# A change to a kernel

A Trainium2 kernel in raw Bass. Each change is traced through the code before it is run; then its result is given, and at the end why.

## The inputs

From the reference program:

~~~python
kernel_name = 'mk_gnn_ffn_d1_gnn_r32_a14cb3'
~~~

The reference program's inputs, by name, type and shape:

~~~text
x: float32 [3125, 256]
src: int32 [50000]
dst: int32 [50000]
edge_attr_194: float32 [50000, 194]
L0_gnn_Wq1: float32 [256, 256]
L0_gnn_bq1: float32 [256]
L0_gnn_Wk1: float32 [256, 256]
L0_gnn_bk1: float32 [256]
L0_gnn_Wv1: float32 [256, 256]
L0_gnn_bv1: float32 [256]
L0_gnn_We1: float32 [194, 256]
L0_gnn_Ws1: float32 [256, 256]
L0_gnn_bs1: float32 [256]
L0_gnn_Wq2: float32 [256, 256]
L0_gnn_bq2: float32 [256]
L0_gnn_Wk2: float32 [256, 256]
L0_gnn_bk2: float32 [256]
L0_gnn_Wv2: float32 [256, 256]
L0_gnn_bv2: float32 [256]
L0_gnn_We2: float32 [194, 256]
L0_gnn_Ws2: float32 [256, 256]
L0_gnn_bs2: float32 [256]
L0_ffn_Wg: float32 [256, 8]
L0_ffn_bg: float32 [8]
L0_ffn_W1: float32 [8, 256, 512]
L0_ffn_b1: float32 [8, 512]
L0_ffn_W2: float32 [8, 512, 256]
L0_ffn_b2: float32 [8, 256]
~~~

## The kernel

This version passes the check below. Parts that the changes do not touch are left out, as marked.

~~~python
from contextlib import ExitStack
import numpy as np
import concourse.bass as bass
from concourse import mybir
from concourse.alu_op_type import AluOpType as ALU
P = 128
N, D, H, C = 3125, 256, 4, 64
NB = -(-N // P)
NP = NB * P
E_REAL, ED = 50000, 194
T = 392
EDGES = T * P
WIN = P // 2
NW = -(-N // WIN)
# ... lines 15 to 20 stand in the diff
EDH, EDR = ED // 2, 7 * (P // 8)
HW = C + 1
ROW = H * HW + H
MAXAT = H * HW
KAT, VAT = 8, 8 + D
SLOT = VAT + D
NULL = S * WIN
CH, CR = 4, T // 4
XN, XH = 8, 512
# ... lines 30 to 41 left out
U32 = mybir.dt.uint32
ds = bass.ds
class Chain:
    def __init__(self, eng, sem, passed=None):
        self.eng, self.sem, self.passed, self.base, self.n = eng, sem, passed, 0, 0
    def after(self, ins, alone=False):
        ins.then_inc(self.sem, 1)
        self.n += 1
        if alone:
            wait_alone(self.eng, self.sem, self.base + self.n, self.passed)
        else:
            self.eng.wait_ge(self.sem, self.base + self.n)
def wait_alone(eng, sem, value, passed):
    eng.wait_ge(sem, value)
    eng.sem_inc(passed, 1)
def kernel_program(nc, a):
    with ExitStack() as ctx:
        dram = lambda name, shape: nc.dram_tensor(name, shape, F32, kind="Internal").ap()
        tables = {"kv": dram("kv_table", (NP, 2 * D)), "skip": dram("skip_table", (NP, D)),
                  "part": dram("partials", (NULL + 1 + T, ROW))}
        scratch = lambda name, shape, dt: nc.dram_tensor(name, shape, dt, kind="Internal").ap()
        tables.update(local=scratch("local_dst", (S, P), BF16), flags=scratch("new_flags", (S, 2 * P), BF16),
# ... lines 64 to 73 stand in the diff
        k.update(q=flags("q", [P, 2 * NB, D]), dst_col=flags("dst_col", [P, S]),
                 last_col=flags("last_col", [P, S]), src_col=flags("src_col", [P, S], U32),
                 flags=flags("flags", [4 * G, HALVES, 2, P], BF16), slots=flags("slots", [1, 2, S], I32),
                 at_n=flags("at_n", [P, WIN]), own_n=flags("own_n", [P, 1]),
                 dlb=flags("dlb", [P, T], I32), dlc=flags("dlc", [CR, CH], I32), node=flags("node", [P, NB]),
# ... lines 79 to 82 left out
        loads = edges.enter_context(EdgeLoads(nc, a, tables, k, 2))
        with ExitStack() as ahead:
            early = lambda name, shape: ahead.enter_context(nc.sbuf_tensor(name, shape, F32))
# ... lines 86 to 92 left out
        edge_pass(nc, a, tables, k, 2, loads)
        edges.close()
        k.update(x1=keep("x1", [P, NB, D]), scratch=keep("scratch", [P, NB, D]),
                 w1=keep("w1", [P, XN, 2, XH]), w2=keep("w2", [P, XN, HC, D]), b1=keep("b1", [P, XN, XH]),
                 b2=keep("b2", [P, XN, D]))
# ... lines 98 to 104 stand in the diff
        experts(nc, a, tables, k, s_wx)
def expert_weights(a, k):
    w = []
    for e in range(XN):
# ... lines 109 to 120 left out
    def sem(name):
        mine.append(nc.alloc_semaphore(prefix + name))
        return mine[-1]
    return sem
class EdgeLoads:
    def __init__(self, nc, a, tables, k, layer):
        self.nc, self.a, self.tables, self.k, self.layer = nc, a, tables, k, layer
        self.ctx = ExitStack()
    def __enter__(self):
        nm = f"e{self.layer}_"
        sb = lambda name, shape, dt=F32: self.ctx.enter_context(self.nc.sbuf_tensor(nm + name, shape, dt))
# ... lines 132 to 141 stand in the diff
        return self.ctx.__exit__(*failure)
    def column(self, u, i, p):
        return u * G + i * PAIRS + p
    def columns(self, u):
        return slice(u * G, (u + 1) * G) if isinstance(u, int) else ds(u * G, G)
    def tiles_of(self, u, p):
        return self.nc.values_load_multi_w_load_instructions(
            self.k["slots"][0:1, 0, self.columns(u)].rearrange("o (i q) -> o i q", i=2)[:, :, p],
            engines=(mybir.EngineType.SP,), min_val=0, max_val=T - 1,
            skip_runtime_bounds_check_because="slot_rows counts at most T begins, less one, and not below 0")[1]
    def rows_of_nodes(self, sp, u, par):
# ... lines 153 to 160 stand in the diff
                         self.a["ft"][ds(t, 1)].rearrange("o r c e -> r (o c) e")).then_inc(self.s_ft[par][p], 16)
    def first_group(self, sp, p):
        if p == 0:
            sp.dma_start(self.we[:], self.a[f"we{self.layer}"]).then_inc(self.s_w, 16)
            self.rows_of_nodes(sp, 0, 0)
        self.features(sp, 0, 0, p)
def setup_and_first(nc, a, tables, k, loads):
    with ExitStack() as ctx:
        sb = lambda name, shape, dt=F32: ctx.enter_context(nc.sbuf_tensor("su_" + name, shape, dt))
        sem = lambda name: ctx.enter_context(nc.semaphore("su_" + name))
# ... lines 171 to 192 left out
        s_last, s_pool, s_v, s_ended, s_idx, s_counted, s_cum, s_null, s_nulled, s_ppassed = (
            sem(n) for n in ("lastLoaded", "pool", "vec", "ended", "idx", "counted", "cum", "null", "nulled", "ppassed"))
        s_slot, s_slots, s_slotrows, s_cut, s_spill, s_back, s_turnA, s_copied, s_turnB, s_source = (
            sem(n) for n in ("slot", "slots", "slotRows", "cut", "spilled", "reloaded", "turnA", "copied", "turnB",
# ... lines 197 to 203 stand in the diff
            sp.dma_start(dfb[:], a["dst_first"][None, :].to_broadcast([P, T])).then_inc(s_last, 16)
            sp.dma_start(dlb[:], a["dst_last"][None, :].to_broadcast([P, T])).then_inc(s_last, 16)
            sp.dma_start(dlc[:], a["dst_last_cols"]).then_inc(s_last, 16)
        def spill(sp):
            sp.wait_ge(s_slots, 1)
            by_row = lambda table: table.rearrange("(r c) x -> r c x", c=SC)
            sp.dma_start(tables["slots"][0].rearrange("(r c) -> r c", c=SC), t_u[:]).then_inc(s_spill, 16)
            sp.dma_start(tables["slots"][1].rearrange("(r c) -> r c", c=SC), w_i[:]).then_inc(s_spill, 16)
            sp.wait_ge(s_cut, CUT)
            sp.dma_start(by_row(tables["local"]), in_win16[:]).then_inc(s_spill, 16)
            sp.dma_start(by_row(tables["flags"]), fresh[:].rearrange("r c w e -> r c (w e)")).then_inc(s_spill, 16)
            sp.wait_ge(s_null, 2)
            sp.dma_start(tables["part"][NULL:NULL + 1], null[:]).then_inc(s_nulled, 16)
        def reload(sp):
            sp.wait_ge(s_spill, 64)
            sp.dma_start(k["slots"][:], tables["slots"][None]).then_inc(s_back, 16)
            for h in range(H):
                sp.dma_start(k["flags"][h * G:(h + 1) * G].rearrange("g u w e -> g u (w e)"),
                             tables["flags"].rearrange("(u g) e -> g u e", g=G)).then_inc(s_back, 16)
# ... lines 223 to 228 left out
        def pool_work(pool):
            c = Chain(pool, s_pool)
            iota = lambda out, pattern, base, ch: c.after(nc.gpsimd.iota(
                out, pattern=pattern, base=base, channel_multiplier=ch, allow_small_or_imprecise_dtypes=True))
# ... lines 233 to 239 left out
            c.after(nc.gpsimd.affine_select(out=k["ident"][:], in_=k["ident"][:], compare_op=ALU.not_equal,
                                            fill=1.0, base=0, pattern=[[-1, P]], channel_multiplier=1))
            c.after(nc.gpsimd.memset(k["chain_mask"][:], 1.0))
            c.after(nc.gpsimd.affine_select(out=k["chain_mask"][:], in_=k["chain_mask"][:],
                                            compare_op=ALU.is_ge, fill=0.0, base=0,
                                            pattern=[[-CR, CH], [1, T]], channel_multiplier=-1))
            wait_alone(pool, s_slots, 1, s_ppassed)
            rows = lambda t: t.rearrange("(t e) -> t e", e=P)
            for i in range(SC):
                for out, table in ((dsts, a["dst"]), (srcs, a["src"])):
# ... lines 250 to 258 stand in the diff
            c.after(nc.gpsimd.memset(wrap[:], 0.0))
            c.after(nc.gpsimd.affine_select(out=wrap[:], in_=wrap[:], compare_op=ALU.not_equal, fill=1.0,
                                            base=-(P - 1), pattern=[[-1, P]], channel_multiplier=1))
# ... lines 262 to 268 stand in the diff
                pool.wait_ge(s_counted, j - 1)
            nc.gpsimd.tensor_copy(idx[:, s:s + 1], tile[:, at(j)]).then_inc(s_idx, 1)
            wait_alone(pool, s_idx, j + 1, s_ppassed)
            nc.gpsimd.indirect_dma_start(inside[:, s], None, a["dst"].rearrange("(t e) -> t e", e=P),
                                         bass.IndirectOffsetOnAxis(idx[:, s:s + 1], 0)).then_inc(s_rows[s], 16)
        def slot_rows(v, c):
# ... lines 275 to 285 left out
            v.wait_ge(s_slot, SC)
# ... lines 287 to 291 left out
        def cut_slots(v):
            c = Chain(v, s_cut)
            v.wait_ge(s_slots, 1)
            v.wait_ge(s_slotrows, 16 * 2 * SC)
# ... lines 296 to 308 left out
        def vector_start(v):
            c = Chain(v, s_v)
            slot_rows(v, c)
            nc.vector.memset(null[:, 0:MAXAT], 0.0).then_inc(s_null, 1)
            nc.vector.memset(null[:, MAXAT:ROW], LOW).then_inc(s_null, 1)
# ... lines 314 to 337 left out
        def vector_turned(v, c, part_no):
# ... lines 339 to 342 left out
            else:
                v.wait_ge(s_turnB, 1)
                nc.vector.tensor_copy(by_slot(k["src_col"]), in_order(ps_b)).then_inc(s_source, 1)
# ... lines 346 to 357 left out
                    tr = nc.tensor.transpose(out[:, i * SR:(i + 1) * SR], rows[:, i], k["ident"][0:SR, 0:SR])
# ... lines 359 to 371 left out
def each(eng, step, n=NB, ring=2, peel=1):
# ... lines 373 to 379 left out
def later(j, ring=2):
# ... lines 381 to 389 left out
def node_blocks(nc, a, tables, k, kind, loads, beside=None):
    gather, norm = kind == "middle", kind == "first"
    with ExitStack() as ctx:
        sb = lambda name, shape, dt=F32: ctx.enter_context(nc.sbuf_tensor(kind + "_" + name, shape, dt))
        sem = lambda name: ctx.enter_context(nc.semaphore(kind + "_" + name))
# ... lines 395 to 400 left out
        s_passed, s_ppassed = sem("passed"), sem("ppassed")
# ... lines 402 to 430 left out
        def _(sp):
# ... lines 432 to 440 left out
            def store(j, s):
# ... lines 442 to 452 left out
                for t, c0, c1 in (("kv", 0, 2 * D), ("skip", 3 * D, 4 * D)):
                    sp.dma_start(rows_of(tables[t], j), outs[:, s, c0:c1]).then_inc(s_st[s], 16)
# ... lines 455 to 465 left out
        def _(pool):
            if beside:
                beside["pool_work"](pool)
            def part_rows(j, s):
                if later(j):
                    pool.wait_ge(s_vec, j * FRONT - (2 * FRONT - 2))
                col = slice(j, j + 1) if isinstance(j, int) else ds(j, 1)
                nc.gpsimd.tensor_copy(idx[:, s], k["rows"][:, col].rearrange("p o r -> p (o r)")
                                      ).then_inc(s_idx, 1)
                wait_alone(pool, s_idx, j + 1, s_ppassed)
                for r in range(2):
                    nc.gpsimd.indirect_dma_start(
                        part[:, s, r], None, tables["part"],
                        bass.IndirectOffsetOnAxis(idx[:, s, r:r + 1], 0)).then_inc(s_part[s], 16)
            def add_x(j, s):
# ... lines 481 to 483 left out
                wait_alone(pool, s_out, j + 1, s_ppassed)
# ... lines 485 to 498 left out
        def _(v):
# ... lines 500 to 564 left out
        def _(act):
# ... lines 566 to 590 left out
        def _(te):
            def turn(j, s):
# ... lines 593 to 595 left out
                nc.tensor.transpose(ps_turn[:, s, 0:P], z[:, s, 0:P], k["ident"][:])
                nc.tensor.transpose(ps_turn[:, s, P:D], z[:, s, P:D], k["ident"][:]).then_inc(s_turn, 1)
# ... lines 598 to 628 left out
def edge_pass(nc, a, tables, k, layer, loads):
    with ExitStack() as ctx:
        nm = f"e{layer}_"
        sb = lambda name, shape, dt=F32: ctx.enter_context(nc.sbuf_tensor(nm + name, shape, dt))
        sem = semaphores(nc, ctx, nm)
        ps = lambda name, shape: ctx.enter_context(nc.psum_tensor(nm + name, shape, F32))
        ps_e, ps_q = ps("ps_e", [P, 2, 2, D]), ps("ps_q", [P, 2, 512])
        ps_s = ps("ps_s", [P, 2, 512])
        ps_l, ps_m = ps("ps_l", [P, 512]), ps("ps_m", [P, 512])
        we, ft, si, drow = loads.we, loads.ft, loads.si, loads.drow
# ... lines 639 to 645 stand in the diff
        seg = sb("seg", [P, 2, G, WIN])
        res = sb("res", [P, 2, PAIRS, ROW])
        s_e, s_q, s_ee, s_prod, s_lg, s_lT, s_scan, s_mT, s_diff, s_w8, s_seg, s_hotT, s_wv, s_sum, s_res, s_max, s_mcol = (
# ... lines 649 to 666 stand in the diff
            return isinstance(u, int) and u < n
        def pair_slot(par, p):
            return (PAIRS * par + p) % 2
        def half_rows(i):
# ... lines 671 to 678 stand in the diff
            return nc.values_load_multi_w_load_instructions(
                k["slots"][0:1, 1, col], engines=(eng,), min_val=0, max_val=NW - 1,
                skip_runtime_bounds_check_because="a slot less its tile is at least 0 and below NW by slot_rows")[1][0]
        def group(ap, u):
            return ap[:, u * G:(u + 1) * G] if isinstance(u, int) else ap[:, ds(u * G, G)]
        @block.sync
        def _(sp):
            def store(u, par, p):
                sp.wait_ge(s_res, u * PAIRS + (p + 1))
# ... lines 688 to 699 stand in the diff
                    if has_c and p:
                        store(u - 1, 1 - par, p - 1)
                    elif has_c and not early(u, 2):
                        store(u - 2, par, PAIRS - 1)
            stages(sp, stage)
            store(HALVES - 1, 1, PAIRS - 1)
            for i in range(2):
# ... lines 707 to 725 stand in the diff
            te.wait_ge(s_w, 16)
            def features(u, par, half2, p):
                pair = u * PAIRS + p
                te.wait_ge(s_ft[par][p], half2 * 32 + 32)
# ... lines 730 to 736 left out
            def queries(u, par, p, window):
                pair = u * PAIRS + p
                if p == 0:
                    wait_alone(te, s_hotT, u + 1, s_tpassed)
# ... lines 741 to 744 left out
                                 k["q"][half_rows(0), ds(window, 1)].rearrange("p o d -> p (o d)"),
                                 start=True, stop=True)
# ... lines 747 to 753 stand in the diff
                if not isinstance(u, int) or pair >= 2:
# ... lines 755 to 761 stand in the diff
                wait_alone(te, s_lg, u * PAIRS + PAIRS, s_tpassed)
                nc.tensor.transpose(ps_l[0:4 * G, 0:P], lg[:, par].rearrange("p h t -> p (h t)"),
                                    k["ident"][:]).then_inc(s_lT, 1)
            def turn_maxima(u):
                if not early(u, 2):
# ... lines 767 to 773 stand in the diff
                    queries(0, 0, 0, window_of(mybir.EngineType.PE, 0, 0, 0))
                if has_c:
                    turn_maxima(u)
                for p in range(PAIRS):
                    if has_a and p + 2 < PAIRS:
                        features(u, par, half2, p + 2)
                    elif has_a and not is_last(u):
                        features(u + 1, 1 - par, half2 + par, p + 2 - PAIRS)
                    if has_a and p + 1 < PAIRS:
                        queries(u, par, p + 1, window_of(mybir.EngineType.PE, u, 0, p + 1))
                    elif has_a and not is_last(u):
                        window = window_of(mybir.EngineType.PE, u + 1, 0, 0)
                        turn_logits(u, par)
                        queries(u + 1, 1 - par, 0, window)
# ... lines 788 to 803 stand in the diff
                mul.then_inc(s_wv, 1)
            def evacuate(u, par, half2, p):
                pair = u * PAIRS + p
                act.wait_ge(s_sum, pair + 1)
                if p == 0 and not early(u, 2):
                    act.wait_ge(s_st[par], half2 * (16 * PAIRS))
                nc.scalar.copy(res[:, par, p], ps_s[:, pair_slot(par, p), 0:ROW]).then_inc(s_res, 1)
# ... lines 811 to 817 left out
            def odd_ahead(u, p):
                if p + 2 < PAIRS:
# ... lines 820 to 826 stand in the diff
                for p in range(PAIRS):
                    if has_a:
                        odd_ahead(u, p)
# ... lines 830 to 839 stand in the diff
                            evacuate(u - 2, par, half2 - 1, PAIRS - 1)
            stages(act, stage)
# ... lines 842 to 861 stand in the diff
                own = lg[:, par].rearrange("e h (i p) -> e i h p", i=2)[:, :, :, p]
                nc.vector.tensor_reduce(own,
                                        prod[:, pair_slot(par, p)].rearrange("p t (h c) -> p t h c", h=H), AX.X,
                                        ALU.add).then_inc(s_lg, 1)
            def scan(u, back):
                half = slice(u - 1, u) if isinstance(u, int) else ds(u - 1, 1)
                new = k["flags"][:, half, int(back)].rearrange("p o e -> p (o e)")
                if not back:
                    v.wait_ge(s_lT, u)
                    nc.vector.tensor_tensor_scan(mT[:, 0, ::-1], new, ps_l[0:4 * G, 0:P], LOW, ALU.add,
                                                 ALU.max).then_inc(s_scan, 1)
                else:
# ... lines 874 to 887 stand in the diff
                    v.wait_ge(s_sum, u * PAIRS - PAIRS)
                nc.vector.tensor_tensor(seg[:, par], k["at_n"][:, None, :].to_broadcast([P, G, WIN]),
                                        group(k["dst_col"], u).unsqueeze(2).to_broadcast([P, G, WIN]),
                                        ALU.is_equal).then_inc(s_seg, 1)
            def turned_hot(u, par, use):
# ... lines 893 to 922 stand in the diff
    with ExitStack() as ctx:
        nm = f"c{layer}_"
        sb = lambda name, shape, dt=F32: ctx.enter_context(nc.sbuf_tensor(nm + name, shape, dt))
        sem = lambda name: ctx.enter_context(nc.semaphore(nm + name))
# ... lines 927 to 933 left out
        s_in, s_t, s_run, s_b, s_r, s_arg, s_exp, s_wgt, s_o, s_out, s_m, s_st = (
            sem(n) for n in ("in", "turned", "run", "spread", "back", "arg", "exp", "wgt", "sums", "out", "m", "st"))
# ... lines 936 to 945 left out
        def _(sp):
            sp.wait_ge(s_in, 16 * CH)
# ... lines 948 to 955 left out
        def _(pool):
            for c in range(CH):
                nc.gpsimd.indirect_dma_start(last[:, c], None, tables["part"][0:NULL], bass.IndirectOffsetOnAxis(
                    k["chain_rows"][:, c:c + 1].bitcast(U32), 0)).then_inc(s_in, 16)
        @block.tensor
        def _(te):
# ... lines 962 to 965 left out
            te.wait_ge(s_in, 16 * CH)
# ... lines 967 to 999 left out
            c.after(nc.vector.tensor_tensor(k["chain_mask"][:], k["chain_mask"][:], same[:], ALU.mult))
            c.after(nc.vector.tensor_tensor(k["chain_new"][:, 1:T], dlb[0:H, 1:T], dlb[0:H, 0:T - 1],
                                            ALU.not_equal))
            c.after(nc.vector.tensor_scalar(k["chain_new"][:, 1:T], k["chain_new"][:, 1:T], LOW, None, ALU.mult))
# ... lines 1004 to 1017 left out
            c.after(nc.vector.tensor_copy(k["rows"][:, :, 0], t1[:]))
# ... lines 1019 to 1023 left out
            c.after(nc.vector.tensor_copy(k["rows"][:, :, 1], t2[:]))
        @block.vector
        def _(v):
# ... lines 1027 to 1029 left out
            nc.vector.tensor_tensor_scan(run[:], k["chain_new"][:], ps_t[0:H, 0:T], LOW, ALU.add, ALU.max
                                         ).then_inc(s_run, 1)
# ... lines 1032 to 1051 left out
        def _(act):
# ... lines 1053 to 1057 left out
            for c in range(CH):
                act.wait_ge(s_o, c + 1)
                nc.scalar.copy(out[:, c, 0:MAXAT], ps_o[0:CR, c, 0:MAXAT]).then_inc(s_out, 1)
            act.wait_ge(s_out, CH)
# ... lines 1062 to 1064 left out
def last_blocks(nc, a, tables, k):
    RP, RZ = 3, 6
# ... lines 1067 to 1069 left out
    with ExitStack() as ctx:
        sb = lambda name, shape, dt=F32: ctx.enter_context(nc.sbuf_tensor("l_" + name, shape, dt))
        sem = lambda name: ctx.enter_context(nc.semaphore("l_" + name))
# ... lines 1073 to 1077 left out
        zT, wg, bg, zero = sb("zT", [P, 2, 2, 2, P]), sb("wg", [P, 2, XN]), sb("bg", [P, XN]), sb("zero", [P, D])
        root = sb("root", [P, 1])
        ps_turn = ctx.enter_context(nc.psum_tensor("l_turn", [P, 2, 2, 2, P], F32))
        ps_sc = ctx.enter_context(nc.psum_tensor("l_scores", [P, 2, 512], F32))
# ... lines 1082 to 1087 stand in the diff
        def width(p):
            return 1 if p == NPAIR - 1 else 2
        def pair_of(ap, p):
# ... lines 1091 to 1098 left out
        def _(sp):
            sp.dma_start(wg[:], a["wg"].rearrange("(c p) n -> p c n", p=P)).then_inc(s_w, 16)
            sp.dma_start(bg[:], a["bg"][None, :].to_broadcast([P, XN])).then_inc(s_w, 16)
            sp.wait_ge(s_zero, 1)
            sp.dma_start(tables["z"][NP:NP + P], zero[:]).then_inc(s_st, 16)
            for p in range(NPAIR):
                rows = slice(2 * p * P, (2 * p + width(p)) * P)
                sp.wait_ge(s_x1, p + 1)
                if p == NPAIR - 1:
                    sp.dma_start(a["out"][rows.start:N], x1[0:N - rows.start, 2 * p]).then_inc(s_st, 16)
                else:
                    sp.dma_start(blocks(a["out"][rows]), pair_of(x1, p)).then_inc(s_st, 16)
                sp.wait_ge(s_z, p + 1)
                sp.dma_start(blocks(tables["z"][rows]), z[:, p % RZ, 0:width(p)]).then_inc(s_zst[p % RZ], 16)
# ... lines 1113 to 1116 left out
        def _(pool):
            nc.gpsimd.memset(zero[:], 0.0).then_inc(s_zero, 1)
            for p in range(NPAIR):
                if p >= RP:
                    pool.wait_ge(s_join, p - RP + 1)
                for i in range(width(p)):
                    for r in range(2):
# ... lines 1124 to 1129 stand in the diff
            def spread(p):
                w, s, ring = width(p), p % 2, p % RP
                landed = sum(2 * width(o) for o in range(ring, p + 1, RP))
                v.wait_ge(s_part[ring], 16 * landed)
# ... lines 1134 to 1142 left out
            def join(p):
                w, s, ring = width(p), p % 2, p % RP
                v.wait_ge(s_first, p + 1)
                for i in range(w):
                    for h in range(H):
                        ins = nc.vector.scalar_tensor_tensor(
                            out=scaled[:, s, i, h], in0=part[:, ring, i, 1, head(h)], scalar=sc[:, s, i, 1, h:h + 1],
                            in1=scaled[:, s, i, h], op0=ALU.mult, op1=ALU.add)
                ins.then_inc(s_join, 1)
                v.wait_ge(s_join, p + 1)
                c.after(nc.vector.tensor_scalar(den[:, 0:w], scaled[:, s, 0:w, :, C], 1e-16, None, ALU.add))
                c.after(nc.vector.reciprocal(den[:, 0:w], den[:, 0:w]))
                c.after(nc.vector.tensor_tensor(joined[:, 0:w].rearrange("p b (h c) -> p b h c", h=H),
                                                scaled[:, s, 0:w, :, 0:C],
                                                den[:, 0:w].unsqueeze(3).to_broadcast([P, w, H, C]), ALU.mult))
                rows = pair_of(x1, p)
                nc.vector.tensor_tensor(rows, joined[:, 0:w], rows, ALU.add).then_inc(s_x1, 1)
# ... lines 1160 to 1175 left out
            def score(p):
# ... lines 1177 to 1180 left out
                nc.vector.tensor_tensor(pair_of(k["scores"], p),
                                        ps_sc[:, s, 0:w * XN].rearrange("p (b n) -> p b n", n=XN),
                                        bg[:, None, :].to_broadcast([P, w, XN]), ALU.add).then_inc(s_score, 1)
# ... lines 1184 to 1203 left out
        def _(act):
            def first_scaled(p):
                w, s, ring = width(p), p % 2, p % RP
# ... lines 1207 to 1219 left out
            def normed(p):
                ring = p % RZ
                act.wait_ge(s_nb, batch_with(p) + 1)
                if p >= RZ:
                    act.wait_ge(s_turn, p - RZ + 1)
                    act.wait_ge(s_zst[ring], 16 * (p // RZ))
# ... lines 1226 to 1255 left out
        def _(te):
            def turn(p):
                s, ring = p % 2, p % RZ
# ... lines 1259 to 1263 left out
                        tr = nc.tensor.transpose(ps_turn[:, s, i, c], z[:, ring, i, c * P:(c + 1) * P], k["ident"][:])
# ... lines 1265 to 1281 left out
def route(nc, k, weights, s_wx):
    with ExitStack() as ctx:
        sb = lambda name, shape, dt=F32: ctx.enter_context(nc.sbuf_tensor("r_" + name, shape, dt))
        sem = lambda name: ctx.enter_context(nc.semaphore("r_" + name))
# ... lines 1286 to 1290 left out
        keep, tot = sb("keep", [P, XN, NB]), sb("tot", [P, XN, NB])
# ... lines 1292 to 1304 left out
        after, expert = sb("after", [1, TX, XN - 1]), sb("expert", [1, TX])
# ... lines 1306 to 1311 left out
        def _(sp):
# ... lines 1313 to 1315 left out
        def _(pool):
            iota = lambda out, pattern, base, ch: nc.gpsimd.iota(
                out, pattern=pattern, base=base, channel_multiplier=ch,
# ... lines 1319 to 1325 left out
            nc.gpsimd.memset(keep[:, :, 1:NB], 1.0).then_inc(s_pool, 1)
            nc.gpsimd.memset(keep[:, :, 0:1], 0.0).then_inc(s_pool, 1)
            nc.gpsimd.memset(zero[:], 0.0).then_inc(s_pool, 1)
        @block.vector
        def _(v):
# ... lines 1331 to 1395 left out
        def _(te):
            te.wait_ge(s_goes, 1)
            goes_f = goes[:].rearrange("p b e -> p (b e)")
            nc.tensor.matmul(ps_pre[:, 0:NB * XN], k["tri"][:], goes_f, start=True, stop=True).then_inc(s_cum, 1)
            nc.tensor.matmul(ps_tot[:, 0:NB * XN], k["ones"][:], goes_f, start=True, stop=True).then_inc(s_cum, 1)
# ... lines 1401 to 1406 left out
def experts(nc, a, tables, k, s_wx):
    with ExitStack() as ctx:
        sb = lambda name, shape, dt=F32: ctx.enter_context(nc.sbuf_tensor("x_" + name, shape, dt))
        sem = lambda name: ctx.enter_context(nc.semaphore("x_" + name))
        ps = lambda name: ctx.enter_context(nc.psum_tensor("x_" + name, [P, 2, 512], F32))
        RING = 4
        LONG = 2 * RING
        rows = sb("rows", [P, LONG], U32)
# ... lines 1415 to 1417 left out
        s_rows, s_tz, s_zT, s_h, s_pre, s_th, s_hid, s_mm, s_y, s_add, s_ppassed = (
            sem(n) for n in ("rows", "turnedZ", "zT", "h", "pre", "turnedH", "hid", "products", "y", "added",
                             "ppassed"))
        s_g = [sem(f"gathered{i}") for i in range(RING)]
# ... lines 1422 to 1426 left out
        def expert_of(eng, j):
            col = slice(j, j + 1) if isinstance(j, int) else ds(j, 1)
            return eng.value_load(k["expert"][0:1, col], min_val=0, max_val=XN - 1)
        @block.gpsimd
        def _(pool):
            def take_rows(j, s, n):
                cols = k["perm"][:, j:j + n] if isinstance(j, int) else k["perm"][:, ds(j, n)]
                nc.gpsimd.tensor_copy(rows[:, s:s + n], cols).then_inc(s_rows, n)
            def gather(j, s):
                wait_alone(pool, s_rows, j + 1, s_ppassed)
                nc.gpsimd.indirect_dma_start(zg[:, s % RING], None, tables["z"],
                                             bass.IndirectOffsetOnAxis(rows[:, s:s + 1], 0)
                                             ).then_inc(s_g[s % RING], 16)
            def add(j, s):
                if has_previous(j):
                    wait_alone(pool, s_add, j * 16, s_ppassed)
                wait_alone(pool, s_y, j + 1, s_ppassed)
# ... lines 1444 to 1461 left out
        def _(te):
            def turn_z(j, slot, use):
                s = slot % 2
                te.wait_ge(s_g[slot], use * 16)
# ... lines 1466 to 1513 left out
        def _(act):
# ... lines 1515 to 1530 left out
        def _(v):
# ... lines 1532 to 1552 left out
        def _(sp):
# ... lines 1554 to 1586 left out
~~~

## The check

Each version is built for the chip and then run in the instruction-level simulator with its race detector on. The run must end, and the outputs must be finite and agree with the reference within bounds. A version can fail by a data race, a semaphore race, a deadlock, NaN or inf, wrong values, a read of memory that it has not written, or a refusal by the build. The simulator fills memory that was never written with NaN and refuses most reads of bytes that still belong to an earlier tile.

## Change 1, to the kernel above

~~~diff
--- before.py
+++ after.py
@@ -15,6 +15,7 @@
 LAST_NODE = NW * WIN - 1
 S = T + NW - 1
 G = 10
+RING = 3
 PAIRS = G // 2
 HALVES = S // G
 SC, SR = PAIRS, 2 * HALVES
@@ -64,10 +65,10 @@
                       slots=scratch("slot_rows", (2, S), I32))
         tables.update(z=dram("z_table", (NP + P, D)))
         keep = lambda name, shape, dt=F32: ctx.enter_context(nc.sbuf_tensor(name, shape, dt))
-        k = {"ident": keep("ident", [P, P]), "tri": keep("tri", [P, P]), "ones": keep("ones", [P, P]),
+        k = {"ident": keep("ident", [P, P]),
              "rows": keep("rows", [P, NB, 2], U32),
              "chain_rows": keep("chain_rows", [CR, CH], I32),
-             "chain_mask": keep("chain_mask", [CR, CH, T]), "chain_new": keep("chain_new", [H, T]),
+             "chain_mask": keep("chain_mask", [CR, CH, T], BF16), "chain_new": keep("chain_new", [H, T]),
              "head_row": keep("head_row", [H, H, CR])}
         edges = ctx.enter_context(ExitStack())
         flags = lambda name, shape, dt=F32: edges.enter_context(nc.sbuf_tensor(name, shape, dt))
@@ -98,7 +99,7 @@
         s_wx = ctx.enter_context(nc.semaphore("expertWeights"))
         weights = expert_weights(a, k)
         chain_pass(nc, a, tables, k, 2, ((k["x1"], blocks(tables["skip"])),), then=(weights[0:2 * WEIGHTS_EARLY], s_wx))
-        k.update(scores=keep("scores", [P, NB, XN]),
+        k.update(tri=keep("tri", [P, P]), ones=keep("ones", [P, P]), scores=keep("scores", [P, NB, XN]),
                  perm=keep("perm", [P, TX], U32), expert=keep("expert", [1, TX], I32))
         last_blocks(nc, a, tables, k)
         route(nc, k, weights[2 * WEIGHTS_EARLY:], s_wx)
@@ -132,10 +133,11 @@
         sem = semaphores(self.nc, self.ctx, nm + "load_")
         self.we = sb("we", [EDR, 2, D])
         self.ft = sb("ft", [EDR, 2, 2, PAIRS, 2, P])
-        self.si = sb("si", [P, 2, G], U32)
+        self.si = sb("si", [P, RING, G], U32)
         self.drow = sb("drow", [P, 2, PAIRS, P], BF16)
         self.s_w = sem("weights")
-        self.s_index, self.s_dr = ([sem(f"{n}{i}") for i in range(2)] for n in ("index", "drow"))
+        self.s_index = [sem(f"index{i}") for i in range(RING)]
+        self.s_dr = [sem(f"drow{i}") for i in range(2)]
         self.s_ft = [[sem(f"features{i}_{p}") for p in range(PAIRS)] for i in range(2)]
         return self
     def __exit__(self, *failure):
@@ -153,8 +155,8 @@
         rows = self.tables["local"][self.columns(u)].rearrange("(i q) e -> i (q e)", i=2)
         sp.dma_start(self.drow[:, par].rearrange("p q e -> p (q e)"),
                      rows[:, None].to_broadcast([2, WIN, PAIRS * P])).then_inc(self.s_dr[par], 16)
-    def index(self, sp, u, par):
-        sp.dma_start(self.si[:, par], self.k["src_col"][:, self.columns(u)]).then_inc(self.s_index[par], 16)
+    def index(self, sp, u, ring):
+        sp.dma_start(self.si[:, ring], self.k["src_col"][:, self.columns(u)]).then_inc(self.s_index[ring], 16)
     def features(self, sp, u, par, p):
         for i, t in enumerate(self.tiles_of(u, p)):
             sp.dma_start(self.ft[:, par, i, p],
@@ -197,7 +199,7 @@
                              "sources"))
         s_rows = [sem(f"rows{i}") for i in range(2)]
         CUT = 11
-        FIRST_SKIP = 2 * G // SC
+        FIRST_SKIP = RING * G // SC
         def at(j):
             return slice(j, j + 1) if isinstance(j, int) else ds(j, 1)
         def load_last(sp):
@@ -250,9 +252,6 @@
                     nc.gpsimd.indirect_dma_start(out[:, i], None, rows(table),
                                                  bass.IndirectOffsetOnAxis(t_u[:, i:i + 1].bitcast(U32), 0)
                                                  ).then_inc(s_slotrows, 16)
-            c.after(nc.gpsimd.memset(k["ones"][:], 1.0))
-            c.after(nc.gpsimd.affine_select(out=k["tri"][:], in_=k["ones"][:], compare_op=ALU.is_ge, fill=0.0,
-                                            base=0, pattern=[[1, P]], channel_multiplier=-1))
             c.after(nc.gpsimd.memset(down[:], 0.0))
             c.after(nc.gpsimd.affine_select(out=down[:], in_=down[:], compare_op=ALU.not_equal, fill=1.0,
                                             base=1, pattern=[[-1, P]], channel_multiplier=1))
@@ -262,7 +261,7 @@
             c.after(nc.gpsimd.memset(k["head_row"][:], 0.0))
             c.after(nc.gpsimd.affine_select(out=k["head_row"][:], in_=k["head_row"][:], compare_op=ALU.not_equal,
                                             fill=1.0, base=0, pattern=[[-1, H], [0, CR]], channel_multiplier=1))
-            assert c.n == 18
+            assert c.n == 16
         def pool_step(pool, j, s, use):
             pool.wait_ge(s_ended, j + 1)
             if later(j):
@@ -639,7 +638,7 @@
         s_w, s_index, s_dr, s_ft = loads.s_w, loads.s_index, loads.s_dr, loads.s_ft
         hotT = sb("hotT", [P, 2, PAIRS, P])
         q_odd = sb("q_odd", [P, PAIRS, D])
-        work = sb("work", [P, 2, 2, PAIRS, SLOT])
+        work = sb("work", [P, RING, 2, PAIRS, SLOT])
         prod = sb("prod", [P, 2, 2, D])
         lg, mT = sb("lg", [P, 2, H, G]), sb("mT", [4 * G, 2, P])
         diff = sb("diff", [P, H, G])
@@ -649,18 +648,21 @@
             sem(n) for n in ("e", "q", "eInSbuf", "prod", "logits", "turned", "scan", "maxT", "diff",
                              "expw", "seg", "hotT", "weighted", "sums", "res", "maxBack", "maxcol"))
         s_tpassed, s_ppassed, s_apassed, s_odd = sem("tpassed"), sem("ppassed"), sem("apassed"), sem("oddQueries")
-        s_g = [[sem(f"gathered{i}_{p}") for p in range(PAIRS)] for i in range(2)]
+        s_g = [[sem(f"gathered{i}_{p}") for p in range(PAIRS)] for i in range(RING)]
         s_st = [sem(f"stored{i}") for i in range(2)]
         block = ctx.enter_context(nc.Block())
         def stages(eng, stage):
-            stage(0, 0, 0, True, False)
-            stage(1, 1, 0, True, True)
-            stage(2, 0, 1, True, True)
-            with eng.Fori(1, HALVES // 2 - 1) as i:
-                stage(i * 2 + 1, 1, i, True, True)
-                stage(i * 2 + 2, 0, i + 1, True, True)
-            stage(HALVES - 1, 1, HALVES // 2 - 1, True, True)
-            stage(HALVES, 0, HALVES // 2, False, True)
+            LOOPS = (HALVES - RING) // (2 * RING)
+            for u in range(RING):
+                stage(u, u % 2, u // 2, u % RING, u // RING, True, u > 0)
+            with eng.Fori(0, LOOPS) as it:
+                for u in range(RING, 3 * RING):
+                    stage(it * (2 * RING) + u, u % 2, it * RING + u // 2, u % RING, it * 2 + u // RING, True, True)
+            for u in range(RING + 2 * RING * LOOPS, HALVES):
+                stage(u, u % 2, u // 2, u % RING, u // RING, True, True)
+            stage(HALVES, HALVES % 2, HALVES // 2, HALVES % RING, HALVES // RING, False, True)
+        def behind(ring, n):
+            return (ring - n) % RING
         def is_last(u):
             return isinstance(u, int) and u == HALVES - 1
         def early(u, n):
@@ -671,8 +673,8 @@
             return slice(i * WIN, (i + 1) * WIN)
         def column(u, i, p):
             return u * G + i * PAIRS + p
-        def all_slots(par):
-            return work[:, par].rearrange("e i p x -> e (i p) x")
+        def all_slots(ring):
+            return work[:, ring].rearrange("e i p x -> e (i p) x")
         def window_of(eng, u, i, p):
             col = column(u, i, p)
             col = slice(col, col + 1) if isinstance(u, int) else ds(col, 1)
@@ -688,12 +690,16 @@
                 lo = u * (G * WIN) + 2 * p * WIN
                 rows = tables["part"][lo:lo + P] if isinstance(u, int) else tables["part"][ds(lo, P)]
                 sp.dma_start(rows, res[:, par, p]).then_inc(s_st[par], 16)
-            def stage(u, par, half2, has_a, has_c):
+            def stage(u, par, half2, ring, third, has_a, has_c):
                 if has_c:
                     sp.wait_ge(s_ee, u * PAIRS)
-                if has_a and not is_last(u):
-                    loads.index(sp, u + 1, 1 - par)
-                    loads.rows_of_nodes(sp, u + 1, 1 - par)
+                if isinstance(u, int) and u == 0:
+                    loads.index(sp, 1, 1)
+                    loads.rows_of_nodes(sp, 1, 1)
+                if not isinstance(u, int) or u + 2 < HALVES:
+                    loads.index(sp, u + 2, behind(ring, 1))
+                    sp.wait_ge(s_hotT, u + 1)
+                    loads.rows_of_nodes(sp, u + 2, par)
                 for p in range(PAIRS):
                     if has_a and not is_last(u):
                         loads.features(sp, u + 1, 1 - par, p)
@@ -707,19 +713,19 @@
                 sp.wait_ge(s_st[i], 16 * PAIRS * (HALVES // 2))
         @block.gpsimd
         def _(pool):
-            def stage(u, par, half2, has_a, has_c):
+            def stage(u, par, half2, ring, third, has_a, has_c):
                 if not has_a:
                     return
-                wait_alone(pool, s_index[par], half2 * 16 + 16, s_ppassed)
+                wait_alone(pool, s_index[ring], third * 16 + 16, s_ppassed)
                 for p in range(PAIRS):
-                    if not early(u, 2):
-                        wait_alone(pool, s_sum, u * PAIRS + (p + 1 - 2 * PAIRS), s_ppassed)
+                    if not early(u, RING):
+                        wait_alone(pool, s_sum, u * PAIRS + (p + 1 - RING * PAIRS), s_ppassed)
                     for i in range(2):
                         g = i * PAIRS + p
-                        nc.gpsimd.indirect_dma_start(work[:, par, i, p, KAT:SLOT], None, tables["kv"],
-                                                     bass.IndirectOffsetOnAxis(si[:, par, g:g + 1], 0),
+                        nc.gpsimd.indirect_dma_start(work[:, ring, i, p, KAT:SLOT], None, tables["kv"],
+                                                     bass.IndirectOffsetOnAxis(si[:, ring, g:g + 1], 0),
                                                      bounds_check=NP - 1, oob_is_err=False
-                                                     ).then_inc(s_g[par][p], 16)
+                                                     ).then_inc(s_g[ring][p], 16)
             stages(pool, stage)
         @block.tensor
         def _(te):
@@ -747,7 +753,7 @@
                 mm = nc.tensor.matmul(ps_q[:, 1, 0:D], hotT[half_rows(1), par, p],
                                       q_odd[half_rows(1), p], start=True, stop=True)
                 mm.then_inc(s_q, 1)
-            def sums(u, par, p):
+            def sums(u, par, ring, p):
                 pair = u * PAIRS + p
                 te.wait_ge(s_seg, u + 1)
                 te.wait_ge(s_wv, pair + 1)
@@ -755,7 +761,7 @@
                     te.wait_ge(s_res, pair - 1)
                 for i in range(2):
                     mm = nc.tensor.matmul(ps_s[i * WIN:(i + 1) * WIN, pair_slot(par, p), 0:ROW],
-                                          seg[:, par, i * PAIRS + p], work[:, par, i, p, 0:ROW],
+                                          seg[:, par, i * PAIRS + p], work[:, ring, i, p, 0:ROW],
                                           start=True, stop=True)
                 mm.then_inc(s_sum, 1)
             def turn_logits(u, par):
@@ -767,7 +773,7 @@
                     te.wait_ge(s_mcol, u - 1)
                 wait_alone(te, s_mT, u, s_tpassed)
                 nc.tensor.transpose(ps_m[:, 0:4 * G], mT[:, 1], k["ident"][0:4 * G, 0:4 * G]).then_inc(s_max, 1)
-            def stage(u, par, half2, has_a, has_c):
+            def stage(u, par, half2, ring, third, has_a, has_c):
                 if isinstance(u, int) and u == 0:
                     for p in range(2):
                         features(0, 0, 0, p)
@@ -788,16 +794,16 @@
                     elif has_a:
                         turn_logits(u, par)
                     if has_c and p:
-                        sums(u - 1, 1 - par, p - 1)
+                        sums(u - 1, 1 - par, behind(ring, 1), p - 1)
                     elif has_c and not early(u, 2):
-                        sums(u - 2, par, PAIRS - 1)
+                        sums(u - 2, par, behind(ring, 2), PAIRS - 1)
             stages(te, stage)
-            sums(HALVES - 1, 1, PAIRS - 1)
+            sums(HALVES - 1, 1, (HALVES - 1) % RING, PAIRS - 1)
         @block.scalar
         def _(act):
-            def weigh(par, p):
+            def weigh(ring, p):
                 for i in range(2):
-                    row = work[:, par, i, p]
+                    row = work[:, ring, i, p]
                     for h in range(H):
                         mul = nc.scalar.activation(row[:, h * HW:h * HW + C], row[:, VAT + h * C:VAT + (h + 1) * C],
                                                    ACT.Copy, scale=row[:, h * HW + C:(h + 1) * HW])
@@ -820,7 +826,7 @@
                     odd_queries(u, p + 2)
                 elif not is_last(u):
                     odd_queries(u + 1, p + 2 - PAIRS)
-            def stage(u, par, half2, has_a, has_c):
+            def stage(u, par, half2, ring, third, has_a, has_c):
                 if isinstance(u, int) and u == 0:
                     for p in range(2):
                         odd_queries(0, p)
@@ -830,10 +836,10 @@
                     if has_c:
                         if p == 0:
                             act.wait_ge(s_mcol, u)
-                            nc.scalar.activation(all_slots(1 - par)[:, :, C:MAXAT:HW], diff[:].rearrange("p h t -> p t h"),
+                            nc.scalar.activation(all_slots(behind(ring, 1))[:, :, C:MAXAT:HW], diff[:].rearrange("p h t -> p t h"),
                                                  ACT.Exp, scale=INV).then_inc(s_w8, 1)
                             act.wait_ge(s_w8, u)
-                        weigh(1 - par, p)
+                        weigh(behind(ring, 1), p)
                         if p:
                             evacuate(u - 1, 1 - par, half2 - 1 + par, p - 1)
                         elif not early(u, 2):
@@ -842,20 +848,20 @@
             evacuate(HALVES - 1, 1, HALVES // 2 - 1, PAIRS - 1)
         @block.vector
         def _(v):
-            def join(u, par, half2, p):
-                v.wait_ge(s_g[par][p], half2 * 32 + 32)
+            def join(u, par, ring, third, p):
+                v.wait_ge(s_g[ring][p], third * 32 + 32)
                 v.wait_ge(s_e, u * PAIRS + (p + 1))
-                rows = work[:, par, :, p, KAT:SLOT].rearrange("p t (o d) -> p t o d", o=2)
+                rows = work[:, ring, :, p, KAT:SLOT].rearrange("p t (o d) -> p t o d", o=2)
                 nc.vector.tensor_tensor(
                     rows, rows, ps_e[:, pair_slot(par, p), :, None, :].to_broadcast([P, 2, 2, D]), ALU.add
                 ).then_inc(s_ee, 1)
-            def product(u, par, p):
+            def product(u, par, ring, p):
                 pair = u * PAIRS + p
                 v.wait_ge(s_ee, pair + 1)
                 v.wait_ge(s_q, pair + 1)
                 if not isinstance(u, int) or pair >= 2:
                     v.wait_ge(s_lg, pair - 1)
-                nc.vector.tensor_tensor(prod[:, pair_slot(par, p)], work[:, par, :, p, KAT:VAT],
+                nc.vector.tensor_tensor(prod[:, pair_slot(par, p)], work[:, ring, :, p, KAT:VAT],
                                         ps_q[:, :, 0:D], ALU.mult).then_inc(s_prod, 1)
             def logits(u, par, p):
                 v.wait_ge(s_prod, u * PAIRS + p + 1)
@@ -874,14 +880,14 @@
                     v.wait_ge(s_scan, u)
                     nc.vector.tensor_tensor_scan(mT[:, 1, ::-1], new, mT[:, 0], LOW, ALU.add,
                                                  ALU.max).then_inc(s_mT, 1)
-            def maxima(u, par):
+            def maxima(u, par, ring):
                 v.wait_ge(s_max, u)
                 if not early(u, 2):
                     v.wait_ge(s_w8, u - 1)
                 col = ps_m[:, 0:4 * G].rearrange("p (h t) -> p h t", h=H)
                 nc.vector.tensor_tensor(diff[:], lg[:, 1 - par], col, ALU.subtract).then_inc(s_diff, 1)
                 last = group(k["last_col"], u - 1)
-                nc.vector.tensor_tensor(all_slots(1 - par)[:, :, MAXAT:ROW], col.rearrange("p h t -> p t h"),
+                nc.vector.tensor_tensor(all_slots(behind(ring, 1))[:, :, MAXAT:ROW], col.rearrange("p h t -> p t h"),
                                         last.unsqueeze(2).to_broadcast([P, G, H]), ALU.mult).then_inc(s_mcol, 1)
             def windows(u, par):
                 if not early(u, 2):
@@ -893,30 +899,30 @@
                 v.wait_ge(s_dr[par], use * 16)
                 nc.vector.tensor_scalar(hotT[:, par], drow[:, par], k["own_n"][:, 0:1], None, ALU.is_equal
                                         ).then_inc(s_hotT, 1)
-            def stage(u, par, half2, has_a, has_c):
+            def stage(u, par, half2, ring, third, has_a, has_c):
                 if isinstance(u, int) and u == 0:
                     turned_hot(0, 0, 1)
                 if has_a:
-                    join(u, par, half2, 0)
+                    join(u, par, ring, third, 0)
                 if has_c:
                     scan(u, False)
                     scan(u, True)
                 if has_a:
-                    product(u, par, 0)
+                    product(u, par, ring, 0)
                 if has_c:
-                    maxima(u, par)
+                    maxima(u, par, ring)
                 if not has_a:
                     return
-                join(u, par, half2, 1)
+                join(u, par, ring, third, 1)
                 logits(u, par, 0)
                 for p in range(1, PAIRS):
-                    product(u, par, p)
+                    product(u, par, ring, p)
                     if p == 2 and not is_last(u):
                         turned_hot(u + 1, 1 - par, half2 + (1 + par))
                     if p == 3:
                         windows(u, par)
                     if p + 1 < PAIRS:
-                        join(u, par, half2, p + 1)
+                        join(u, par, ring, third, p + 1)
                     logits(u, par, p)
             stages(v, stage)
 def chain_pass(nc, a, tables, k, layer, ahead, then=None, places=False):
@@ -1082,6 +1088,7 @@
         s_w, s_dm, s_sc, s_first, s_join, s_vec, s_x1, s_mv, s_var, s_std, s_nb, s_z, s_turn, s_zT, s_mm, s_score, s_zero, s_st = (
             sem(n) for n in ("weights", "dm", "sc", "firstScaled", "joined", "vec", "x1", "mv", "var", "std", "nb", "z", "turned", "zT",
                              "products", "score", "zero", "stored"))
+        s_ones = sem("ones")
         s_part = [sem(f"part{i}") for i in range(RP)]
         s_zst = [sem(f"zStored{i}") for i in range(RZ)]
         block = ctx.enter_context(nc.Block())
@@ -1124,6 +1131,10 @@
                         nc.gpsimd.indirect_dma_start(part[:, p % RP, i, r], None, tables["part"],
                                                      bass.IndirectOffsetOnAxis(k["rows"][:, 2 * p + i, r:r + 1], 0)
                                                      ).then_inc(s_part[p % RP], 16)
+            nc.gpsimd.memset(k["ones"][:], 1.0).then_inc(s_ones, 1)
+            pool.wait_ge(s_ones, 1)
+            nc.gpsimd.affine_select(out=k["tri"][:], in_=k["ones"][:], compare_op=ALU.is_ge, fill=0.0,
+                                    base=0, pattern=[[1, P]], channel_multiplier=-1)
         @block.vector
         def _(v):
             c = Chain(v, s_vec)
~~~

### Trace

1. The diff, in order.
   - Global `RING = 3`.
   - `tri` and `ones` leave the first `k` and are allocated after `chain_pass`; `chain_mask` becomes BF16.
   - `si` has three slots, with three `s_index` semaphores; `s_dr` stays at two. `index` takes a ring slot.
   - `FIRST_SKIP` follows `RING`. Pool setup loses two chained operations, and its assertion goes from 18 to 16.
   - `work` and `s_g` become three deep; `stages` is unrolled by six and passes `ring` and `third`.
   - SP loads indices and node rows two stages ahead, with a new wait on `s_hotT`. Pool, PE, ACT and Vector index `work` by ring.
   - `last_blocks` builds `ones` and `tri` on Pool, using `s_ones`.

2. Stage arithmetic. S = 392+49-1 = 440, HALVES = 44, LOOPS = 41//6 = 6. The prologue runs u = 0, 1, 2; the loop covers 3..38; the tail covers 39..43; then comes stage 44. At `it=0`, u=3 gives par 1, half2 1, ring 0, third 1. At `it=5`, u=30+8=38 gives par 0, half2 19, ring 2, third 12, and 38 = 3*12+2. Adding 6 keeps both parities and ring slots. Stage 44 gets par 0, half2 22, ring 2. Every stage appears once with matching indices.

3. Can the index slot be overwritten while a gather uses it? Stage u loads index u+2 into `behind(ring,1)`, the slot of u-1. SP first waits `s_ee >= u*PAIRS`. The joins of u-1 waited for all their gathers (`third*32+32`), so those gathers have read `si`. Pool's wait on that `s_index` preceded the gathers, so later increments cannot meet it either. At u=0 the destinations are slots 1 and 2, both first uses. Slot 0's first load is in left-out lines and keeps the same argument value. The tail loads 41, 42 and 43 at u = 39, 40, 41, then stops. Closed by `s_ee`.

4. Node rows: u+2 goes to `drow[:, par]`, last read by `turned_hot(u)`. That instruction raises `s_hotT` to u+1, exactly the new wait. `turned_hot(1)` uses `s_dr[1] >= 16`, `turned_hot(2)` uses `s_dr[0] >= 32`, and `turned_hot(3)` gets use 1+1=2, hence 32 on `s_dr[1]`. Each second load starts only after the first was awaited by Vector, so two in-flight DMAs never fill one count.
   Can the wait hang SP before it loads features? At u=0, `turned_hot(0)` needs only the rows of `first_group`. Later, `s_ee >= 5u` already includes join(u-1,4), which follows `turned_hot(u)` in Vector's stage u-1. No cycle arises.

5. Reuse of `work`. For u=3, p=0, Pool waits `s_sum >= 15+1-15 = 1`, the sum of pair (0,0), the last reader of that slot. For u=38, p=4: 190+5-15 = 180 is pair (35,4), and 35%3 = 38%3 = 2. For u=43, p=4, 205 is pair (40,4), also ring 1. The product and weighting of the pair precede its sum through `s_lg`, `s_mcol`, `s_w8` and `s_wv`. Join counts are 32 per third; Pool's next use follows the sum and therefore the join's wait.

6. Do consumers choose the right slot? At stage u, maxima, exp and weigh use `behind(ring,1)`, and PE uses that or `behind(ring,2)` for u-2. At stage 44 these are slots 1 (43) and 0 (42). The trailing sum uses 43%3 = 1. `seg`, `lg`, `hotT`, `res` and features remain two deep, with the original half2. A third gather slot does not move their consumers.

7. Skipped rows. Gathers use `oob_is_err=False`, so the first fill of three slots must skip nothing. Three groups hold 30 table columns; at SC=5 that is 6 rows, which `RING * G // SC` supplies. With 4 the third slot could have kept NaN. The code that applies FIRST_SKIP is left out.

8. SBUF during the edge pass, in bytes per partition.
   - Kept: 512+200+16+3136+1568+1568 = 7000.
   - Edge state: 51200+5280+22528+3520+256+4+1568+16+100 = 84472.
   - Loads: 2048+20480+120+2560 = 25208.
   - Pass: 5120+5120+62400+4096+320+1024+160+5120+10560 = 93920.
   
   The sum is 210600, against about 212992 (208 KiB) by the Trainium skill, SBUF. That leaves 2392 bytes for lines 79 to 82 and padding, which are left out. The visible sum fits, but narrowly; without the 4160 bytes recovered it would be 214760. This remains a risk, not a finding.

9. `chain_mask` in BF16 holds only 0 and 1, both exact. Pool memset and select write it; Vector multiplies it by `same`, a mixed-type elementwise operation whose arithmetic is FP32 by the Trainium skill, VectorE. Its use in weighting is left out. Halving the storage changes no value.

10. Removal of `ones` and `tri` from setup. The old chain was ten operations, then ones, tri, down, down, wrap, wrap, head, head. Wrap ended at 16; now it ends at 14 and head ends at 16. Would an old consumer's count be missed? A wait of 14 or 16 is still reached, and the needed matrix is ready by then. Only an unseen wait for 17 or 18 would hang; no printed line has one, and `head_row` serves the later chain pass.

11. New writes in `last_blocks`: memset raises `s_ones`, Pool waits for 1, then selects into `tri`. That closes the cross-core hazard. The printed PE reads of `tri` and `ones` are in `route`, which follows that block's end. The names are added to `k` before `last_blocks`. `affine_select` carries no increment, so the block boundary must order it; no printed instruction reads it earlier. Seven extra semaphores (one index, five gather, one ones) are few beside the 256 on the core, of which some are reserved, though the full total cannot be formed.

12. Forecast: no printed access fails. The riskiest new access is the gather into `work[:, ring, ...]`, closed by `s_sum` at `u*PAIRS + p+1 - RING*PAIRS`. The remaining doubt is SBUF fit first, then unseen `s_pool` waits. The version should pass.

Verdict before the run: it passes the check (chance of passing: 77 in 100).

### Result

The version passed the check. It also gave the right result on a Trainium2 chip.

## Why change 1 passed

A near version produced NaN or inf:

~~~text
NonfiniteError: e1_work has 418 nan elements, 0.31890869140625%
~~~

From that version to this one:

~~~diff
--- before.py
+++ after.py
@@ -200,5 +200,5 @@
         s_rows = [sem(f"rows{i}") for i in range(2)]
         CUT = 11
-        FIRST_SKIP = 2 * G // SC
+        FIRST_SKIP = RING * G // SC
         def at(j):
             return slice(j, j + 1) if isinstance(j, int) else ds(j, 1)
~~~

The gathers run with `bounds_check=NP - 1, oob_is_err=False`, so a skipped index leaves its row of `work` as it was. The first fill of each slot must therefore skip nothing. `work` now has three slots of G=10 columns, 30 in all, and `FIRST_SKIP = RING * G // SC` gives 6 rows of SC=5. The near version kept `2 * G // SC`, which is 4 rows or 20 columns, so skips could begin with stage 2, the first user of slot 2.

Its message fits: 418 elements at 0.3189 percent means 131072 checked, and `work[:, ring, :, p, KAT:SLOT]` in `join` covers 128*2*512 = 131072. That `join` is the reader is likely, since the message names only `e1_work`. 418 is less than one row of 512, so part of the skipped bytes probably held older finite data.

The deciding rule comes from the code's skipping gather and the simulator's NaN fill. Later reuse waits on `s_sum` with `RING * PAIRS`: at u=3, p=0 the value is 1.

The trace in hindsight. The forecast was right. Step 7 names the risk that the near run realised, with the right values 6 and 4, though the lines that apply FIRST_SKIP are left out. Step 5 closes slot reuse: 180 is pair (35,4) and 205 is pair (40,4). No step misses a fault; only step 11's "cross-core hazard" is loose, since the memset and the select both cover all 128 partitions from partition 0, so each Q7 core reads only what it wrote itself. The sums of step 8 recount to 210600 and 2392 bytes spare. The result settles its doubt about space, step 10's doubt about unseen `s_pool` waits, and the unseen use of the BF16 mask in step 9. Step 11 rested on the block boundary ordering the final `affine_select`.

To carry over. When a ring filled by gathers that skip out-of-bounds rows gets deeper, recount how many first fills must skip nothing, and check that the limit follows the new depth as the reuse waits do.
